# A change to a kernel

A Trainium2 kernel in Tile for eight cores. Each change is traced through the code before it is run; then its result is given, and at the end why.

## The inputs

From the reference program:

~~~python
kernel_name = 'mk_seq_preln_d1_jaxref_r4_a699bd'
~~~

The reference program's inputs, by name, type and shape, before any split over the cores:

~~~text
L0_attn_x: bfloat16 [8, 1024, 256]
L0_attn_w_qkva: bfloat16 [768, 256]
L0_attn_gamma: bfloat16 [256]
L0_ffn_router_w: bfloat16 [256, 8]
L0_ffn_w0_kernel: bfloat16 [8, 256, 1368]
L0_ffn_w1_kernel: bfloat16 [8, 256, 1368]
L0_ffn_wo_kernel: bfloat16 [8, 1368, 256]
~~~

## The kernel

This version passes the check below. Parts that the changes do not touch are left out, as marked.

~~~python
from contextlib import ExitStack
import concourse.bass as bass
import concourse.tile as tile
from concourse import mybir
from concourse.libnrt import (
    PhysicalAddress,
    get_dma_mask_from_physical,
    logical_to_physical_core_id,
)
F32 = mybir.dt.float32
F16 = mybir.dt.float16
BF16 = mybir.dt.bfloat16
# ... lines 13 to 16 left out
ACTF = mybir.ActivationFunctionType
ET = mybir.EngineType
X = mybir.AxisListType.X
T = 1024
D = 256
H = 1368
E = 8
C = 256
KT = T // 128
HC = 11
LN_EPS = 1e-5
# ... lines 28 to 31 left out
def kernel(tc, ins, outs):
    nc = tc.nc
    x_d = ins["L0_attn_x"]
    wq_d = ins["L0_attn_w_qkva"]
    gm_d = ins["L0_attn_gamma"]
    rw_d = ins["L0_ffn_router_w"]
    w0_d = ins["L0_ffn_w0_kernel"]
    w1_d = ins["L0_ffn_w1_kernel"]
    wo_d = ins["L0_ffn_wo_kernel"]
    out = outs[0]
    with (
# ... lines 43 to 48 stand in the diff
        xr = x_d[0].rearrange("(k p) d -> p k d", p=128)
        for q in range(4):
            eng = nc.sync if q % 2 == 0 else nc.scalar
            eng.dma_start(out=xs[:, 2 * q : 2 * q + 2, :], in_=xr[:, 2 * q : 2 * q + 2, :])
        wq = bp.tile([128, 6, D], BF16, name="wq")
        nc.sync.dma_start(out=wq[:], in_=wq_d[:, :].rearrange("(c p) d -> p c d", p=128))
        gm = cp.tile([128, 2], F32, name="gm")
        nc.gpsimd.dma_start(out=gm[:], in_=gm_d[:].rearrange("(p j) -> p j", j=2))
        rwb = cp.tile([128, 2, E], BF16, name="rwb")
        nc.scalar.dma_start(out=rwb[:], in_=rw_d[:, :].rearrange("(p j) e -> p j e", j=2))
        w0s, w1s, wos = [], [], []
        def load_expert(e):
            w0 = wp.tile([128, 2, H], BF16, name="w0")
            w1 = wp.tile([128, 2, H], BF16, name="w1")
            wo = wp.tile([128, HC, D], BF16, name="wo")
# ... lines 64 to 70 left out
            w0s.append(w0)
            w1s.append(w1)
            wos.append(wo)
        xn = bp.tile([128, T, 2], BF16, name="xn")
        x1td = bp.tile([128, KT, D], F32, name="x1td")
        accd = tc.dram_tile([T + 256, D], F32, name="accd")
        mv = cp.tile([128, KT, 2], F32, name="mv")
        mv2 = cp.tile([128, KT, 2], F32, name="mv2")
        rstd = cp.tile([128, KT], F32, name="rstd")
        lg = cp.tile([128, KT, E], F32, name="lg")
        oh = cp.tile([128, 2, KT, E], BF16, name="oh")
        mx = cp.tile([128, KT, 8], F32, name="mx")
        ix = cp.tile([128, KT, 8], U32, name="ix")
        ec = cp.tile([128, 2, KT], F32, name="ec")
# ... lines 85 to 95 stand in the diff
            one = cp.tile([128, 1], F32, name="one")
            nc.vector.memset(one[:], 1.0)
            dummy = cp.tile([128, 4], F32, name="dummy")
            nc.scalar.activation(dummy[:, 0:1], one[:], ACTF.Sigmoid)
            mhalf = cp.tile([128, KT], F32, name="mhalf")
            nc.vector.memset(mhalf[:], -0.5)
            ones256 = cp.tile([128, 128], BF16, name="ones256")
            nc.vector.memset(ones256[:], 1.0 / D)
            onesb = cp.tile([128, 128], BF16, name="onesb")
            nc.vector.memset(onesb[:], 1.0)
# ... lines 106 to 108 left out
            idb = ib[:, 0, 0:128]
            nc.gpsimd.memset(idb, 0.0)
            nc.gpsimd.affine_select(
                out=idb, in_=idb, compare_op=ALU.not_equal, fill=1.0, base=0,
                pattern=[[-1, 128]], channel_multiplier=1,
# ... lines 114 to 116 left out
            nc.vector.tensor_copy(idf, idb)
            trif = cp.tile([128, 128], F32, name="trif")
            nc.gpsimd.memset(trif[:], 1.0)
            nc.gpsimd.affine_select(
                out=trif[:], in_=trif[:], compare_op=ALU.is_gt, fill=0.0, base=0,
                pattern=[[1, 128]], channel_multiplier=-1,
            )
            io8 = cp.tile([128, E], F32, name="io8")
            nc.gpsimd.iota(io8[:], pattern=[[1, E]], base=0, channel_multiplier=0, allow_small_or_imprecise_dtypes=True)
            tok2 = cp.tile([128, 2 * KT], F16, name="tok2")
            nc.gpsimd.iota(tok2[:], pattern=[[0, 2], [128, KT]], base=0, channel_multiplier=1, allow_small_or_imprecise_dtypes=True)
            dum = cp.tile([128, 24], F32, name="dum")
            nc.gpsimd.iota(dum[:], pattern=[[0, 8], [128, 3]], base=T, channel_multiplier=1, allow_small_or_imprecise_dtypes=True)
            def warm_up(n, tag):
                pw_ = pp.tile([128, 512], F32, name="pwarm", tag=tag, bufs=4)
                for i in range(n):
                    nc.tensor.matmul(pw_[:], lhsT=warm[:, 0:128], rhs=warm[:], start=True, stop=True)
            warm_up(8, "att")
            h = ap_.tile([128, KT, D], F32, name="h")
# ... lines 136 to 138 left out
            def stats1(k):
                st = cp.tile([128, 6], F32, name=f"st{k}")
                nc.vector.bn_stats(out=st[:], in_=xs[:, k, :])
                return lambda: nc.vector.bn_aggr(out=mv[:, k, :], in_=st[:])
            def scale1(f):
                ks = slice(f * 4, f * 4 + 4)
                nc.vector.tensor_scalar(vfl[:, ks], mv[:, ks, 1], LN_EPS, 1e-24 / D, ALU.add, ALU.mult)
                nc.vector.tensor_tensor(vfl[:, ks], vfl[:, ks], mv[:, ks, 1], ALU.max)
                nc.gpsimd.tensor_tensor(r1[:, ks], vfl[:, ks], mhalf[:, 0:4], ALU.pow)
            def norm1(f):
                ks = slice(f * 4, f * 4 + 4)
# ... lines 150 to 152 left out
                if f == 0:
                    nc.gpsimd.tensor_scalar(
                        h[:, 3, :], xs[:, 3, :], mv[:, 3, 0:1], r1[:, 3:4], ALU.subtract, ALU.mult
                    )
                for k in range(f * 4, f * 4 + on_dve):
                    nc.vector.tensor_scalar(
                        h[:, k, :], xs[:, k, :], mv[:, k, 0:1], r1[:, k : k + 1], ALU.subtract, ALU.mult
                    )
                for k in range(f * 4 + 2, f * 4 + 4) if f == 1 else ():
                    nc.scalar.activation(
                        h[:, k, :], xs[:, k, :], ACTF.Identity, bias=nmr[:, k : k + 1], scale=r1[:, k : k + 1]
                    )
            hhi = ap_.tile([128, 2, T], BF16, name="hhi")
            hlo = ap_.tile([128, 2, T], BF16, name="hlo")
            def turn(f, j):
                ph = pp.tile([128, 512], F32, name="ph", tag="tp", bufs=4)
                for kk in range(4):
                    nc.tensor.transpose(ph[:, kk * 128 : (kk + 1) * 128], h[:, f * 4 + kk, j::2], idf)
                return ph
            def split(f, j, ph):
                sl = slice(f * 512, (f + 1) * 512)
                nc.scalar.activation(hhi[:, j, sl], ph[:], ACTF.Copy, scale=gm[:, j : j + 1])
                nc.vector.scalar_tensor_tensor(
                    hlo[:, j, sl], ph[:], gm[:, j : j + 1], hhi[:, j, sl], ALU.mult, ALU.subtract
# ... lines 177 to 182 left out
            wT = ap_.tile([128, 2, 3 * D], BF16, name="wT")
            for j in range(2):
                pw = pp.tile([128, 3 * D], BF16, name="pw", tag="tp", bufs=4)
                for c in range(6):
                    nc.tensor.transpose(pw[:, c * 128 : (c + 1) * 128], wq[:, c, j::2], idb)
                nc.scalar.copy(wT[:, j, :], pw[:])
            warm_up(4, "att")
            norm1(0)
            aggs.append(stats1(7))
# ... lines 192 to 197 left out
            load_expert(0)
            trib = cp.tile([128, 128], BF16, name="trib")
            nc.gpsimd.tensor_copy(trib[:], trif[:])
            io16 = cp.tile([128, 136], F16, name="io16")
            nc.gpsimd.iota(io16[:], pattern=[[16, 136]], base=0, channel_multiplier=0, allow_small_or_imprecise_dtypes=True)
            io128 = cp.tile([128, 24], F16, name="io128")
            nc.gpsimd.iota(io128[:], pattern=[[128, 24]], base=0, channel_multiplier=0, allow_small_or_imprecise_dtypes=True)
            nio = cp.tile([128, 128], F16, name="nio")
            nc.gpsimd.iota(nio[:], pattern=[[-1, 128]], base=0, channel_multiplier=0, allow_small_or_imprecise_dtypes=True)
# ... lines 207 to 212 stand in the diff
                load_expert(e)
            norm1(1)
            def proj(f, s, jj):
                sl = slice(f * 512, (f + 1) * 512)
                ps = pp.tile([128, 512], F32, name="pj", tag="att", bufs=4)
                n = 0
                for src in (hhi, hlo):
                    for j in range(2):
                        nc.tensor.matmul(
                            ps[:], lhsT=wT[:, j, s * D + jj : (s + 1) * D : 2], rhs=src[:, j, sl],
# ... lines 223 to 225 left out
                return ps
            def gate_(pa):
                a = ap2.tile([128, 512], F32, name="a")
                nc.scalar.activation(a[:], pa[:], ACTF.Sigmoid)
                return a
            ys = [[None, None], [None, None]]
            def scan(f, jj, a, pkv):
                y = ap2.tile([128, 512], F32, name=f"y{jj}")
                nc.vector.tensor_tensor_scan(
                    y[:], a[:], pkv[:], 0.0 if f == 0 else ys[0][jj][:, 511:512], ALU.mult, ALU.add
# ... lines 236 to 238 left out
            def outp(f, jj, pq):
                nc.vector.tensor_tensor(qys[f][:, jj, :], ys[f][jj][:], pq[:], ALU.mult)
            xT = ap_.tile([128, 2, T], BF16, name="xT")
            def turn_x(f):
                px = pp.tile([128, 2, 512], BF16, name="px", tag="tp", bufs=4)
                for kk in range(4):
                    for j in range(2):
                        nc.tensor.transpose(px[:, j, kk * 128 : (kk + 1) * 128], xs[:, f * 4 + kk, j::2], idb)
                nc.scalar.copy(xT[:, :, f * 512 : (f + 1) * 512], px[:])
            pa0, k0 = [pp.tile([128, 512], F32, name="pj", tag="att", bufs=4) for _ in range(2)]
            for n, (src, j) in enumerate(((hhi, 0), (hhi, 1), (hlo, 0), (hlo, 1))):
                for ps, sx in ((pa0, 2), (k0, 1)):
                    nc.tensor.matmul(
                        ps[:], lhsT=wT[:, j, sx * D : (sx + 1) * D : 2], rhs=src[:, j, 0:512], start=(n == 0), stop=(n == 3),
# ... lines 253 to 269 left out
            prw = pp.tile([128, E], F32, name="prw", tag="tp", bufs=4)
            for j in range(2):
                nc.tensor.matmul(prw[:], lhsT=ones256[:], rhs=rwb[:, j, :], start=(j == 0), stop=(j == 1))
            rwc = cp.tile([128, 2, E], F32, name="rwc")
            nc.vector.tensor_tensor(rwc[:], rwb[:], prw[:].unsqueeze(1).to_broadcast([128, 2, E]), ALU.subtract)
            rwh = cp.tile([128, 2, E], BF16, name="rwh")
            nc.vector.tensor_copy(rwh[:], rwc[:])
            rwl = cp.tile([128, 2, E], BF16, name="rwl")
            nc.vector.tensor_tensor(rwl[:], rwc[:], rwh[:], ALU.subtract)
# ... lines 279 to 285 left out
            def x_part(k):
                pt = pp.tile([128, 272], F32, name="pt", tag="tp", bufs=4)
                ts = slice(k * 128, (k + 1) * 128)
                for j in range(2):
                    nc.tensor.matmul(
                        pt[:, j * 128 : j * 128 + 136], lhsT=xT[:, j, ts], rhs=ib[:, j, :], start=(j == 0), stop=False, skip_group_check=True
                    )
                for j in range(2):
                    nc.tensor.matmul(
                        pt[:, 128:136], lhsT=xT[:, j, ts], rhs=rwl[:, j, :], start=False, stop=False, skip_group_check=True
                    )
                return pt
            def y_part(k, j, pt):
                f, kk = divmod(k, 4)
                nc.tensor.matmul(
                    pt[:, j * 128 : j * 128 + 136], lhsT=qys[f][:, j, kk * 128 : (kk + 1) * 128], rhs=iff[:, j, :],
                    start=False, stop=(j == 1), skip_group_check=True,
                )
            sums = cp.tile([128, 2, KT], F32, name="sums")
            nmean = cp.tile([128, KT], F32, name="nmean")
            def keep_x1(k, pt):
                nc.scalar.activation(
                    x1td[:, k, :].rearrange("t (p j) -> t j p", j=2),
                    pt[:, 0:272].rearrange("t (j b) -> t j b", j=2)[:, :, 0:128],
                    ACTF.Copy, accum_out=sums[:, 0, k : k + 1],
# ... lines 311 to 325 stand in the diff
                nc.vector.tensor_copy(ec[:, :, ks], ix[:, ks, 0:2].rearrange("p k c -> p c k"))
                nc.vector.tensor_tensor(
                    oh[:, :, ks, :],
                    ec[:, :, ks].unsqueeze(3).to_broadcast([128, 2, 4, E]),
                    io8[:].unsqueeze(1).unsqueeze(1).to_broadcast([128, 2, 4, E]),
                    ALU.is_equal,
                )
            def count(f):
                ks = slice(f * 4, f * 4 + 4)
                if f == 0:
                    nc.tensor.matmul(
                        pc[:].rearrange("p c k e -> p (c k e)"), lhsT=seven[:], rhs=onesb[:], start=True, stop=False, skip_group_check=True
                    )
                nc.tensor.matmul(pc[:, :, ks, :], lhsT=trib[:], rhs=oh[:, :, ks, :], start=False, stop=False, skip_group_check=True)
                for dk in range(1, 4):
                    nc.tensor.matmul(
                        pc[:, :, f * 4 + dk : f * 4 + 4, :], lhsT=onesb[:], rhs=oh[:, :, f * 4 : f * 4 + 4 - dk, :],
                        start=False, stop=(f == 1 and dk == 3), skip_group_check=True,
                    )
                if f == 0:
                    for k in range(4):
                        nc.tensor.matmul(
                            pc[:, :, 4:8, :], lhsT=onesb[:],
                            rhs=oh[:, :, k : k + 1, :].to_broadcast([128, 2, 4, E]),
                            start=False, stop=False, skip_group_check=True,
# ... lines 351 to 383 stand in the diff
                y_part(k, 0, pt)
# ... lines 385 to 397 stand in the diff
            outp(1, 1, pq1)
            count(0)
            pn = pp.tile([128, E], F32, name="pn", tag="att", bufs=4)
            for k in range(4):
                nc.tensor.matmul(pn[:], lhsT=onesb[:], rhs=oh[:, 0, k, :], start=(k == 0), stop=False)
            pts = [x_part(k) for k in range(4, 8)]
# ... lines 404 to 428 stand in the diff
            nc.vector.tensor_tensor(pos[:, 0], pc[:, 0], oh[:, 0], ALU.mult)
            nc.vector.tensor_tensor(
# ... lines 431 to 508 stand in the diff
                    oh1[:, sl, :], nio[:].unsqueeze(1).to_broadcast([128, 2, 128]),
                    l128[:, sl].unsqueeze(2).to_broadcast([128, 2, 128]), ALU.is_equal,
                )
            def slot_cols(half, c):
                sl = slice(8 * half, 8 * half + 8)
                if c == 2:
                    nc.vector.tensor_tensor(
                        o24[:, sl, 2, :], io128[:].unsqueeze(1).to_broadcast([128, 8, 24]),
                        h128[:, sl].unsqueeze(2).to_broadcast([128, 8, 24]), ALU.is_equal,
                    )
                else:
                    val = (tok2[:], gf)[c]
# ... lines 521 to 568 stand in the diff
                        start=(c == 0), stop=(c == HC - 1),
                    )
# ... lines 571 to 592 stand in the diff
            def cmb(e, hf, k):
                nc.tensor.matmul(
# ... lines 595 to 652 stand in the diff
                base = arm.logical - rank
                phys = lambda r: logical_to_physical_core_id(base + r, arm.node_id_4, trn_type="TRN2")
                if rank == 0:
                    def own(eng, a, b):
                        eng.dma_start(
                            out=out[0, a * 128 : b * 128, :].rearrange("(u p) d -> p u d", p=128), in_=mine[:, a:b, :]
                        )
                    own(nc.sync, 0, 2)
                    own(nc.scalar, 2, 4)
                    inc = sum(bin(get_dma_mask_from_physical(phys(r), phys(0))).count("1") for r in range(1, 8))
                    cc.wait_entry_barrier(synchronizes=[every[:]])
                    for k in range(KT):
                        cc.wait_inc(cc.sems[k], inc, acquire=[every[:, k]])
                        eng = nc.sync if k % 2 == 0 else nc.scalar
                        eng.dma_start(
# ... lines 668 to 672 left out
                else:
                    pa = PhysicalAddress.from_phys(phys(0), node_id=arm.node_id_4)
                    for k in range(KT):
                        cc.remote_dma(
                            every[:, k, rank, :], mine[:, k, :], remote_sem=cc.sems[k], pid=pa.pnc, routing_id=pa.rid,
                            dma_engine_mask=get_dma_mask_from_physical(phys(rank), phys(0)),
                        )
~~~

## The check

Each version is built for the chip and then run in the instruction-level simulator with its race detector on. The run must end, and the outputs must be finite and agree with the reference within bounds. A version can fail by a data race, a semaphore race, a deadlock, NaN or inf, wrong values, a read of memory that it has not written, or a refusal by the build. The simulator fills memory that was never written with NaN and refuses most reads of bytes that still belong to an earlier tile. Tile gives a tile its slot at its first write; tiles of one tag take their slots in the order in which the code first writes them, while other ready work may be reordered; a deadlock over slots is found when the kernel is built.

## Change 1, to the kernel above

~~~diff
--- before.py
+++ after.py
@@ -43,6 +43,7 @@
         tc.sbuf_pool(name="const", bufs=1) as cp,
         tc.sbuf_pool(name="wts", bufs=5) as wp,
         tc.sbuf_pool(name="big", bufs=1) as bp,
+        tc.psum_pool(name="ps", bufs=1) as pp,
         ExitStack() as ctx,
     ):
         xs = bp.tile([128, KT, D], BF16, name="xs")
@@ -85,11 +86,11 @@
         idx = cp.tile([128, E, 16], U16, name="idx")
         tg = cp.tile([128, 3, 24], F32, name="tg")
         sidx = cp.tile([128, 24], U32, name="sidx")
+        region = ExitStack()
+        region.enter_context(tc.manual_schedule(engines={ET.PE, ET.Activation, ET.DVE, ET.Pool}))
         with (
             tc.sbuf_pool(name="att", bufs=1) as ap_,
             tc.sbuf_pool(name="att2", bufs=2) as ap2,
-            tc.psum_pool(name="pa", bufs=1) as pp,
-            tc.manual_schedule(engines={ET.PE, ET.Activation, ET.DVE, ET.Pool}),
         ):
             warm = cp.tile([128, 512], BF16, name="warm")
             nc.vector.memset(warm[:], 0.0)
@@ -207,6 +208,9 @@
             nc.gpsimd.tensor_scalar(nio[:], nio[:], 7.5, None, ALU.add)
             zero = cp.tile([128, D], F32, name="zero")
             nc.gpsimd.memset(zero[:], 0.0)
+            sio = cp.tile([128, C], F16, name="sio")
+            nc.gpsimd.iota(sio[:], pattern=[[1, C]], base=0, channel_multiplier=0, allow_small_or_imprecise_dtypes=True)
+            nc.gpsimd.tensor_scalar(sio[:], sio[:], -7.5, None, ALU.add)
             io1k = cp.tile([128, T], F16, name="io1k")
             nc.gpsimd.iota(io1k[:], pattern=[[1, T]], base=0, channel_multiplier=0, allow_small_or_imprecise_dtypes=True)
             for e in range(1, E):
@@ -311,15 +315,10 @@
                 )
                 nc.gpsimd.tensor_scalar(nmean[:, k : k + 1], sums[:, 0, k : k + 1], -1.0 / D, None, ALU.mult)
             def spread(k):
-                junk = ap2.tile([128, D], BF16, name="junk")
+                junk = cp.tile([128, D], BF16, name="junk", bufs=2)
                 nc.scalar.activation(
                     junk[:], x1td[:, k, :], ACTF.Square, bias=nmean[:, k : k + 1], accum_out=sums[:, 1, k : k + 1]
                 )
-            def top2(k, pt):
-                nc.vector.max(out=mx[:, k, :], in_=pt[:, 128:136])
-                def index():
-                    nc.vector.max_index(out=ix[:, k, :], in_max=mx[:, k, :], in_values=pt[:, 128:136])
-                return index
             pc = pp.tile([128, 2, KT, E], F32, name="pc", tag="att", bufs=4)
             def choose(f):
                 ks = slice(f * 4, f * 4 + 4)
@@ -351,33 +350,31 @@
                         )
             var = cp.tile([128, KT], F32, name="var")
             nm2 = cp.tile([128, KT], F32, name="nm2")
-            def scale2(f):
-                ks = slice(f * 4, f * 4 + 4)
-                nc.gpsimd.tensor_scalar(var[:, ks], sums[:, 1, ks], 1.0 / D, LN_EPS, ALU.mult, ALU.add)
-                nc.gpsimd.tensor_tensor(rstd[:, ks], var[:, ks], mhalf[:, 0:4], ALU.pow)
-                nc.gpsimd.tensor_tensor(nm2[:, ks], nmean[:, ks], rstd[:, ks], ALU.mult)
-            def norm2(f, engines):
-                xnt = ap2.tile([128, 4, D], BF16, name="xnt")
-                pxn = pp.tile([128, 2, 512], BF16, name="pxn", tag="tp", bufs=4)
-                for kk in range(4):
-                    k = f * 4 + kk
-                    eng = engines[kk]
-                    if eng is nc.scalar:
-                        nc.scalar.activation(
-                            xnt[:, kk, :], x1td[:, k, :], ACTF.Identity, bias=nm2[:, k : k + 1], scale=rstd[:, k : k + 1]
-                        )
-                    else:
-                        eng.tensor_scalar(
-                            xnt[:, kk, :], x1td[:, k, :], rstd[:, k : k + 1], nm2[:, k : k + 1], ALU.mult, ALU.add
-                        )
+            xnt = cp.tile([128, KT, D], BF16, name="xnt")
+            def norm2(k, eng):
+                if eng is nc.scalar:
+                    nc.scalar.activation(
+                        xnt[:, k, :], x1td[:, k, :], ACTF.Identity, bias=nm2[:, k : k + 1], scale=rstd[:, k : k + 1]
+                    )
+                else:
+                    eng.tensor_scalar(
+                        xnt[:, k, :], x1td[:, k, :], rstd[:, k : k + 1], nm2[:, k : k + 1], ALU.mult, ALU.add
+                    )
+            def turn_xn(f):
+                pxn = pp.tile([128, 2, 512], BF16, name="pxn", tag="att", bufs=4)
                 for kk in range(4):
                     for j in range(2):
-                        nc.tensor.transpose(pxn[:, j, kk * 128 : (kk + 1) * 128], xnt[:, kk, j::2], idb)
+                        nc.tensor.transpose(pxn[:, j, kk * 128 : (kk + 1) * 128], xnt[:, f * 4 + kk, j::2], idb)
                 return pxn
             def keep_xn(f, pxn, a, b):
                 nc.scalar.copy(
                     xn[:, f * 512 + a : f * 512 + b, :].rearrange("p t j -> p j t"), pxn[:, :, a:b]
                 )
+            def top2(ks, pts):
+                for i, k in enumerate(ks):
+                    nc.vector.max(out=mx[:, k, :], in_=pts[i][:, 128:136])
+                for i, k in enumerate(ks):
+                    nc.vector.max_index(out=ix[:, k, :], in_max=mx[:, k, :], in_values=pts[i][:, 128:136])
             pts = []
             for k in range(4):
                 pt = x_part(k)
@@ -385,13 +382,15 @@
                 y_part(k, 1, pt)
                 pts.append(pt)
             pq0 = proj(1, 0, 0)
+            top2(range(4), pts)
             for k in range(4):
-                top2(k, pts[k])()
                 nc.vector.tensor_copy(lg[:, k, :], pts[k][:, 128:136])
                 keep_x1(k, pts[k])
             for k in range(4):
                 spread(k)
-            scale2(0)
+            nc.gpsimd.tensor_scalar(var[:, 0:4], sums[:, 1, 0:4], 1.0 / D, LN_EPS, ALU.mult, ALU.add)
+            nc.gpsimd.tensor_tensor(rstd[:, 0:4], var[:, 0:4], mhalf[:, 0:4], ALU.pow)
+            nc.gpsimd.tensor_tensor(nm2[:, 0:4], nmean[:, 0:4], rstd[:, 0:4], ALU.mult)
             choose(0)
             outp(1, 0, pq0)
             pq1 = proj(1, 0, 1)
@@ -404,25 +403,29 @@
             for j in range(2):
                 for k in range(4, 8):
                     y_part(k, j, pts[k - 4])
-            pxn0 = norm2(0, [nc.vector] * 4)
+            for k in range(4):
+                norm2(k, nc.vector)
             for k in range(4, 8):
-                g = top2(k, pts[k - 4])
-                g()
+                keep_x1(k, pts[k - 4])
+            spread(4)
+            spread(5)
+            top2(range(4, 8), pts)
+            choose(1)
+            for k in range(4, 8):
                 nc.vector.tensor_copy(lg[:, k, :], pts[k - 4][:, 128:136])
-            keep_x1(4, pts[0])
-            keep_x1(5, pts[1])
-            spread(4)
-            keep_x1(6, pts[2])
-            spread(5)
-            keep_x1(7, pts[3])
-            spread(6)
-            spread(7)
-            scale2(1)
-            keep_xn(0, pxn0, 0, 512)
-            choose(1)
+            warm_up(2, "att")
+            pxn0 = turn_xn(0)
             for k in range(4, 8):
                 nc.tensor.matmul(pn[:], lhsT=onesb[:], rhs=oh[:, 0, k, :], start=False, stop=(k == KT - 1))
             count(1)
+            for k in (6, 7):
+                st2 = cp.tile([128, 6], F32, name=f"st2_{k}")
+                nc.vector.bn_stats(out=st2[:], in_=x1td[:, k, :])
+                nc.vector.bn_aggr(out=mv2[:, k, :], in_=st2[:])
+            nc.gpsimd.tensor_scalar(var[:, 4:6], sums[:, 1, 4:6], 1.0 / D, LN_EPS, ALU.mult, ALU.add)
+            nc.gpsimd.tensor_scalar(var[:, 6:8], mv2[:, 6:8, 1], LN_EPS, None, ALU.add)
+            nc.gpsimd.tensor_tensor(rstd[:, 4:8], var[:, 4:8], mhalf[:, 0:4], ALU.pow)
+            nc.gpsimd.tensor_tensor(nm2[:, 4:8], nmean[:, 4:8], rstd[:, 4:8], ALU.mult)
             cnt = cp.tile([128, E], F32, name="cnt")
             nc.vector.tensor_scalar(cnt[:], pn[:], float(C), None, ALU.min)
             pos = cp.tile([128, 2, KT, E], F32, name="pos")
@@ -431,78 +434,109 @@
                 pos[:, 1], pc[:, 1], cnt[:].unsqueeze(1).to_broadcast([128, KT, E]), ALU.add
             )
             nc.vector.tensor_tensor(pos[:, 1], pos[:, 1], oh[:, 1], ALU.mult)
-            pcs = cp.tile([128, 2 * KT], F32, name="pcs")
-            nc.vector.tensor_reduce(
-                out=pcs[:], in_=pos[:].rearrange("p c k e -> p (c k) e"), axis=X, op=ALU.add
-            )
-            pxn1 = norm2(1, [nc.scalar] * 3 + [nc.gpsimd])
-            keep_xn(1, pxn1, 0, 256)
-            keep_xn(1, pxn1, 256, 512)
+            v0 = cp.tile([128, KT], F32, name="v0")
+            nc.vector.tensor_tensor(v0[:], pos[:, 0, :, 0], pos[:, 1, :, 0], ALU.add)
+            pick = cp.tile([128, KT, C], BF16, name="pick")
+            def picks(k):
+                nc.vector.tensor_scalar(pick[:, k, :], sio[:], v0[:, k : k + 1], None, ALU.is_equal)
+            psx = [pp.tile([128, C], F32, name=f"psx{j}", tag="tp", bufs=4) for j in range(2)]
+            def sel(k, j):
+                nc.tensor.matmul(
+                    psx[j][:], lhsT=xnt[:, k, j::2], rhs=pick[:, k, :], start=(k == 0), stop=(k == KT - 1)
+                )
+            warm_up(2, "att")
+            for k in range(4):
+                picks(k)
+                sel(k, 0)
+                sel(k, 1)
+            nc.scalar.activation(dummy[:, 2:3], one[:], ACTF.Exp)
+            keep_xn(0, pxn0, 0, 256)
+            keep_xn(0, pxn0, 256, 512)
+            norm2(4, nc.scalar)
+            norm2(5, nc.scalar)
+            norm2(6, nc.gpsimd)
+            norm2(7, nc.vector)
+            for k in range(4, 8):
+                picks(k)
+            for j in range(2):
+                for k in range(4, 8):
+                    sel(k, j)
+            x0 = cp.tile([128, 2, C], BF16, name="x0")
+            for j in range(2):
+                nc.vector.tensor_copy(x0[:, j, :], psx[j][:])
+            ex = cp.tile([128, KT, E], F32, name="ex")
+            nc.gpsimd.tensor_tensor(ex[:], lg[:], mx[:, :, 0:1].to_broadcast([128, KT, E]), ALU.subtract)
+            d12 = cp.tile([128, KT], F32, name="d12")
+            nc.gpsimd.tensor_tensor(d12[:], mx[:, :, 1], mx[:, :, 0], ALU.subtract)
+            nc.gpsimd.tensor_tensor(d12[:], d12[:], rstd[:], ALU.mult)
+            nc.gpsimd.tensor_tensor(ex[:], ex[:], rstd[:].unsqueeze(2).to_broadcast([128, KT, E]), ALU.mult)
+            nc.scalar.activation(d12[:], d12[:], ACTF.Exp)
+            nc.scalar.activation(ex[:], ex[:], ACTF.Exp)
+            nc.scalar.activation(dummy[:, 1:2], ex[:, 0, 0:1], ACTF.Gelu_apprx_tanh)
             B16 = 1.5 * 2 ** 27
-            t16 = cp.tile([128, 2 * KT], F32, name="t16")
-            nc.vector.tensor_scalar(t16[:], pcs[:], float(C) - 7.5, B16, ALU.min, ALU.add)
-            pcl = cp.tile([128, 2 * KT], F32, name="pcl")
-            nc.vector.tensor_scalar(pcl[:], pcs[:], float(C) - 7.5, None, ALU.min)
+            B128 = 1.5 * 2 ** 30
+            NT = 2 * KT
+            pcs = cp.tile([128, NT], F32, name="pcs")
+            pcl = cp.tile([128, NT], F32, name="pcl")
+            t16 = cp.tile([128, NT], F32, name="t16")
+            ec272 = cp.tile([128, NT], F32, name="ec272")
+            m16 = cp.tile([128, NT], F16, name="m16")
+            l16 = cp.tile([128, NT], F16, name="l16")
+            ol = cp.tile([128, NT, 16], F16, name="ol")
+            olr = cp.tile([128, NT, 8, 16], F16, name="olr")
+            t128 = cp.tile([128, NT], F32, name="t128")
+            ec3 = cp.tile([128, NT], F32, name="ec3")
+            h128 = cp.tile([128, NT], F16, name="h128")
+            l128 = cp.tile([128, NT], F16, name="l128")
+            es = cp.tile([128, KT], F32, name="es")
+            gate = cp.tile([128, 2, KT], F32, name="gate")
+            o24 = cp.tile([128, NT, 3, 24], F16, name="o24")
+            oh1 = cp.tile([128, NT, 128], F16, name="oh1")
+            gf = gate[:].rearrange("p c k -> p (c k)")
             ecf = ec[:].rearrange("p c k -> p (c k)")
-            ec272 = cp.tile([128, 2 * KT], F32, name="ec272")
-            nc.vector.tensor_scalar(ec272[:], ecf, 272.0, None, ALU.mult)
-            m16 = cp.tile([128, 2 * KT], F16, name="m16")
-            nc.vector.scalar_tensor_tensor(m16[:], t16[:], -B16, ec272[:], ALU.add, ALU.add)
-            l16 = cp.tile([128, 2 * KT], F16, name="l16")
-            nc.vector.scalar_tensor_tensor(l16[:], t16[:], -B16, pcl[:], ALU.add, ALU.subtract)
             def cmp_one_hot(out_ap, iota_ap, val, n):
                 nc.vector.tensor_tensor(
-                    out_ap, iota_ap.unsqueeze(1).to_broadcast([128, 2 * KT, n]),
-                    val[:].unsqueeze(2).to_broadcast([128, 2 * KT, n]), ALU.is_equal,
-                )
-            def times(out_ap, in_ap, val, n):
+                    out_ap, iota_ap.unsqueeze(1).to_broadcast([128, NT, n]),
+                    val[:].unsqueeze(2).to_broadcast([128, NT, n]), ALU.is_equal,
+                )
+            def small1():
+                nc.vector.tensor_reduce(
+                    out=pcs[:], in_=pos[:].rearrange("p c k e -> p (c k) e"), axis=X, op=ALU.add
+                )
+                nc.vector.tensor_scalar(ec272[:], ecf, 272.0, None, ALU.mult)
+                nc.vector.tensor_scalar(t16[:], pcs[:], float(C) - 7.5, B16, ALU.min, ALU.add)
+                nc.vector.tensor_scalar(pcl[:], pcs[:], float(C) - 7.5, None, ALU.min)
+                nc.vector.tensor_scalar(ec3[:], ecf, 384.0, None, ALU.mult)
+                nc.vector.tensor_scalar(t128[:], pcl[:], -56.0, B128, ALU.add, ALU.add)
+                nc.vector.scalar_tensor_tensor(l16[:], t16[:], -B16, pcl[:], ALU.add, ALU.subtract)
+                nc.vector.scalar_tensor_tensor(m16[:], t16[:], -B16, ec272[:], ALU.add, ALU.add)
+            def table1():
+                cmp_one_hot(ol[:], nio[:, 0:16], l16, 16)
+            oms = {}
+            def table2(e, n):
+                oms[e] = cp.tile([128, NT, 17 * n], F16, name=f"om{e}")
+                cmp_one_hot(oms[e][:], io16[:, 17 * e : 17 * (e + n)], m16, 17 * n)
+            def table3():
                 nc.vector.tensor_tensor(
-                    out_ap, in_ap, val.unsqueeze(2).to_broadcast([128, 2 * KT, n]), ALU.mult
-                )
-            ol = cp.tile([128, 2 * KT, 16], F16, name="ol")
-            cmp_one_hot(ol[:], nio[:, 0:16], l16, 16)
-            om0 = cp.tile([128, 2 * KT, 34], F16, name="om0")
-            cmp_one_hot(om0[:], io16[:, 0:34], m16, 34)
-            times(ol[:], ol[:], tok2[:], 16)
-            olr = cp.tile([128, 2 * KT, 8, 16], F16, name="olr")
-            nc.vector.tensor_copy(olr[:], ol[:].unsqueeze(2).to_broadcast([128, 2 * KT, 8, 16]))
-            pidx = pp.tile([128, 34], F32, name="pidx", tag="att", bufs=4)
-            for i in range(2 * KT):
-                nc.tensor.matmul(
-                    pidx[:], lhsT=olr[:, i].rearrange("p a b -> p (a b)"), rhs=om0[:, i, :], start=(i == 0), stop=(i == 2 * KT - 1)
-                )
-            B128 = 1.5 * 2 ** 30
-            t128 = cp.tile([128, 2 * KT], F32, name="t128")
-            nc.vector.tensor_scalar(t128[:], pcl[:], -56.0, B128, ALU.add, ALU.add)
-            ec3 = cp.tile([128, 2 * KT], F32, name="ec3")
-            nc.vector.tensor_scalar(ec3[:], ecf, 384.0, None, ALU.mult)
-            nc.vector.tensor_scalar(
-                idx[:, 0:2, :], pidx[:].rearrange("p (e c) -> p e c", c=17)[:, :, 0:16], 2.0, None, ALU.mult
-            )
-            warm_up(10, "att")
-            om1 = cp.tile([128, 2 * KT, 102], F16, name="om1")
-            cmp_one_hot(om1[:], io16[:, 34:136], m16, 102)
-            ex = cp.tile([128, KT, E], F32, name="ex")
-            nc.vector.tensor_tensor(ex[:], lg[:], mx[:, :, 0:1].to_broadcast([128, KT, E]), ALU.subtract)
-            nc.vector.tensor_tensor(ex[:], ex[:], rstd[:].unsqueeze(2).to_broadcast([128, KT, E]), ALU.mult)
-            nc.scalar.activation(ex[:], ex[:], ACTF.Exp)
-            d12 = cp.tile([128, KT], F32, name="d12")
-            nc.vector.tensor_tensor(d12[:], mx[:, :, 1], mx[:, :, 0], ALU.subtract)
-            nc.vector.tensor_tensor(d12[:], d12[:], rstd[:], ALU.mult)
-            nc.scalar.activation(d12[:], d12[:], ACTF.Exp)
-            nc.scalar.activation(dummy[:, 1:2], d12[:, 0:1], ACTF.Gelu_apprx_tanh)
-            h128 = cp.tile([128, 2 * KT], F16, name="h128")
-            nc.vector.scalar_tensor_tensor(h128[:], t128[:], -B128, ec3[:], ALU.add, ALU.add)
-            l128 = cp.tile([128, 2 * KT], F16, name="l128")
-            nc.vector.scalar_tensor_tensor(l128[:], t128[:], -B128, pcl[:], ALU.add, ALU.subtract)
-            es = cp.tile([128, KT], F32, name="es")
-            nc.vector.tensor_reduce(out=es[:], in_=ex[:], axis=X, op=ALU.add)
-            gate = cp.tile([128, 2, KT], F32, name="gate")
-            nc.vector.reciprocal(gate[:, 0, :], es[:])
-            nc.vector.tensor_tensor(gate[:, 1, :], d12[:], gate[:, 0, :], ALU.mult)
-            o24 = cp.tile([128, 2 * KT, 3, 24], F16, name="o24")
-            oh1 = cp.tile([128, 2 * KT, 128], F16, name="oh1")
-            gf = gate[:].rearrange("p c k -> p (c k)")
+                    ol[:], ol[:], tok2[:].unsqueeze(2).to_broadcast([128, NT, 16]), ALU.mult
+                )
+            def table4():
+                nc.vector.tensor_copy(olr[:], ol[:].unsqueeze(2).to_broadcast([128, NT, 8, 16]))
+            def table5(e, n):
+                pidx = pp.tile([128, 17 * n], F32, name="pidx", tag="tp", bufs=4)
+                for i in range(NT):
+                    nc.tensor.matmul(
+                        pidx[:], lhsT=olr[:, i].rearrange("p a b -> p (a b)"), rhs=oms[e][:, i, :], start=(i == 0), stop=(i == NT - 1)
+                    )
+                nc.vector.tensor_scalar(
+                    idx[:, e : e + n, :], pidx[:].rearrange("p (e c) -> p e c", c=17)[:, :, 0:16], 2.0, None, ALU.mult
+                )
+            def small2():
+                nc.vector.tensor_reduce(out=es[:], in_=ex[:], axis=X, op=ALU.add)
+                nc.vector.scalar_tensor_tensor(h128[:], t128[:], -B128, ec3[:], ALU.add, ALU.add)
+                nc.vector.scalar_tensor_tensor(l128[:], t128[:], -B128, pcl[:], ALU.add, ALU.subtract)
+                nc.vector.reciprocal(gate[:, 0, :], es[:])
+                nc.vector.tensor_tensor(gate[:, 1, :], d12[:], gate[:, 0, :], ALU.mult)
             def token_rows(i):
                 sl = slice(2 * i, 2 * i + 2)
                 nc.vector.tensor_tensor(
@@ -521,48 +555,68 @@
                     nc.vector.tensor_tensor(
                         o24[:, sl, c, :], o24[:, sl, 2, :], val[:, sl].unsqueeze(2).to_broadcast([128, 8, 24]), ALU.mult
                     )
-            for i in range(3):
-                token_rows(i)
-            later = [lambda i=i: token_rows(i) for i in range(3, 8)]
-            later += [lambda f=f, c=c: slot_cols(f, c) for c in (2, 0, 1) for f in range(2)]
-            nc.scalar.dma_start(out=accd[0:T, :].rearrange("(k p) d -> p k d", p=128), in_=x1td[:])
-            nc.scalar.dma_start(out=accd[T : T + 256, :].rearrange("(u p) d -> p u d", u=2), in_=zero[:].unsqueeze(1).to_broadcast([128, 2, D]))
+            def slot_table():
+                ptg = pp.tile([128, 3, 24], F32, name="ptg", tag="tp", bufs=4)
+                for i in range(NT):
+                    nc.tensor.matmul(ptg[:], lhsT=oh1[:, i], rhs=o24[:, i], start=(i == 0), stop=(i == NT - 1))
+                nc.vector.tensor_copy(tg[:], ptg[:])
+                tmp = cp.tile([128, 24], F32, name="tmp")
+                nc.vector.scalar_tensor_tensor(tmp[:], tg[:, 2], -1.0, dum[:], ALU.add, ALU.mult)
+                nc.vector.tensor_tensor(sidx[:], tg[:, 0], tmp[:], ALU.subtract)
+            small1()
+            table1()
         bp2 = ctx.enter_context(tc.sbuf_pool(name="big2", bufs=1))
         every = bp2.tile([128, KT, 8, D], BF16, name="every")
         mine = bp2.tile([128, KT, D], BF16, name="mine")
-        with (
-            tc.sbuf_pool(name="moe", bufs=2) as mp,
-            tc.psum_pool(name="pm", bufs=1) as pp,
-        ):
-            NS = 7
-            xgs = {}
-            def gather(e):
+        with tc.sbuf_pool(name="moe", bufs=2) as mp:
+            NS = E - 1
+            xgs = {0: [x0[:, j, :] for j in range(2)]}
+            def gather(e, used):
                 xg = mp.tile([128, 512, 2], BF16, name="xg", bufs=2)
                 nc.gpsimd.indirect_copy(xg[:], xn[:], idx[:, e : e + 2, :].rearrange("p e c -> p (e c)"), True)
-                for u in range(2):
-                    xgs[e + u] = xg[:, u * C : (u + 1) * C, :]
-            gather(0)
-            hids, eos_, combs = {}, {}, {}
-            eot = {}
+                for ee in used:
+                    xgs[ee] = [xg[:, (ee - e) * C : (ee - e + 1) * C, j] for j in range(2)]
+            hids, eos_, combs, eot = {}, {}, {}, {}
+            last = []
             def w01(e, c):
                 n = chunk_rows(c)
                 if c == 0:
                     hids[e] = mp.tile([128, HC, C], BF16, name="hid")
-                ab = pp.tile([128, 2, C], F32, name="ab", tag="ab", bufs=4)
-                for w, wt in enumerate((w0s[e], w1s[e])):
-                    for j in range(2):
-                        nc.tensor.matmul(
-                            ab[0:n, w, :], lhsT=wt[:, j, c * 128 : c * 128 + n], rhs=xgs[e][:, :, j],
-                            start=(w == 0 and j == 0), stop=(j == 1), skip_group_check=True,
-                        )
+                ab = pp.tile([128, 2, C], F32, name="ab", tag="att", bufs=4)
+                order = [(j, w) for j in range(2) for w in range(2)] if e == 0 else [(j, w) for w in range(2) for j in range(2)]
+                for i, (j, w) in enumerate(order):
+                    nc.tensor.matmul(
+                        ab[0:n, w, :], lhsT=(w0s, w1s)[w][e][:, j, c * 128 : c * 128 + n], rhs=xgs[e][j],
+                        start=(i == 0), stop=(j == 1), skip_group_check=True,
+                    )
                 g = mp.tile([128, C], BF16, name="g", bufs=3)
                 nc.scalar.activation(g[0:n], ab[0:n, 0, :], ACTF.Gelu_apprx_tanh)
                 nc.vector.tensor_tensor(hids[e][0:n, c, :], g[0:n], ab[0:n, 1, :], ALU.mult)
+            def scatter(e):
+                new = []
+                for hf in range(2):
+                    col = 3 * e + hf
+                    sc = nc.gpsimd.indirect_dma_start(
+                        out=accd[:, :], out_offset=bass.IndirectOffsetOnAxis(ap=sidx[:, col : col + 1], axis=0),
+                        in_=eos_[e][:, hf, :], in_offset=None, compute_op=ALU.add,
+                    )
+                    new.append(sc)
+                tc.declare_no_dep(
+                    new[1].ins, new[0].ins, reason="slots of one expert are distinct tokens, empty ones distinct spare rows"
+                )
+                after(new[0], last)
+                last[:] = new
+            def after(ins, earlier):
+                for p in earlier:
+                    tc.add_manual_dep(
+                        ins.ins, p.ins.name, mybir.DependencyInfo(mybir.DependencyClass.Sync, mybir.DependencyReason.DATA),
+                        reason="sums in memory",
+                    )
             def wo_(e, c):
                 n = chunk_rows(c)
                 if c == 0:
-                    eot[e] = [pp.tile([128, D], F32, name="eo", tag="eo", bufs=4) for _ in range(2)]
-                    eos_[e] = mp.tile([128, 2, D], F32 if e < NS else BF16, name="eos" if e < NS else "eosb")
+                    eot[e] = [pp.tile([128, D], F32, name="eo", tag="tp", bufs=4) for _ in range(2)]
+                    eos_[e] = mp.tile([128, 2, D], F32 if e < NS else BF16, name="eos" if e < NS else "eosb", bufs=2 if e < NS else 1)
                 for hf in range(2):
                     nc.tensor.matmul(
                         eot[e][hf][:], lhsT=hids[e][0:n, c, hf * 128 : (hf + 1) * 128], rhs=wos[e][0:n, c, :],
@@ -571,22 +625,21 @@
                 if c == HC - 1:
                     for hf in range(2):
                         col = 3 * e + hf
-                        if e == E - 1 and hf == 1:
+                        if e == 0:
+                            nc.scalar.copy(eos_[e][:, hf, :], eot[e][hf][:])
+                        elif e == E - 1 and hf == 1:
                             nc.vector.tensor_scalar(eos_[e][:, hf, :], eot[e][hf][:], tg[:, 1, col : col + 1], None, ALU.mult)
                         else:
                             nc.scalar.activation(eos_[e][:, hf, :], eot[e][hf][:], ACTF.Copy, scale=tg[:, 1, col : col + 1])
-                        if e < NS:
-                            sc = nc.gpsimd.indirect_dma_start(
-                                out=accd[:, :], out_offset=bass.IndirectOffsetOnAxis(ap=sidx[:, col : col + 1], axis=0),
-                                in_=eos_[e][:, hf, :], in_offset=None, compute_op=ALU.add,
-                            )
-                            if hf == 0:
-                                first = sc
-                            else:
-                                tc.declare_no_dep(sc.ins, first.ins, reason="slots of one expert are distinct tokens, empty ones distinct spare rows")
+                    if 0 < e < NS:
+                        scatter(e)
+            def first_scatter():
+                for hf in range(2):
+                    nc.gpsimd.tensor_scalar(eos_[0][:, hf, :], eos_[0][:, hf, :], tg[:, 1, hf : hf + 1], None, ALU.mult)
+                scatter(0)
             def make_comb(e, u):
                 if u == 0:
-                    combs[e] = mp.tile([128, 2, T], BF16, name="comb")
+                    combs[e] = mp.tile([128, 2, T], BF16, name="comb", bufs=1)
                 nc.vector.tensor_scalar(
                     combs[e][:, u, :], io1k[:], tg[:, 0, 3 * e + u : 3 * e + u + 1], None, ALU.is_equal
                 )
@@ -595,58 +648,57 @@
                     acc[k // 2][:, k % 2, :], lhsT=combs[e][:, hf, k * 128 : (k + 1) * 128], rhs=eos_[e][:, hf, :],
                     start=(hf == 0 and k % 2 == 0), stop=(hf == 1), skip_group_check=True,
                 )
-            LAG = 3
-            with tc.manual_schedule(engines={ET.PE, ET.DVE}):
-                for g in range(E * HC + LAG):
-                    e, c = divmod(g, HC)
-                    if e < E:
-                        w01(e, c)
-                    if g >= LAG:
-                        wo_(*divmod(g - LAG, HC))
-                    if e == 0 and c == 3:
-                        pidx1 = pp.tile([128, 102], F32, name="pidx1", tag="eo", bufs=4)
-                        for i in range(2 * KT):
-                            nc.tensor.matmul(
-                                pidx1[:], lhsT=olr[:, i].rearrange("p a b -> p (a b)"), rhs=om1[:, i, :],
-                                start=(i == 0), stop=(i == 2 * KT - 1),
-                            )
-                        nc.vector.tensor_scalar(
-                            idx[:, 2:8, :], pidx1[:].rearrange("p (e c) -> p e c", c=17)[:, :, 0:16], 2.0, None, ALU.mult
-                        )
-                        gather(2)
-                    if later:
-                        later.pop(0)()
-                        if not later:
-                            ptg = pp.tile([128, 3, 24], F32, name="ptg", tag="eo", bufs=4)
-                            for i in range(2 * KT):
-                                nc.tensor.matmul(ptg[:], lhsT=oh1[:, i], rhs=o24[:, i], start=(i == 0), stop=(i == 2 * KT - 1))
-                            nc.vector.tensor_copy(tg[:], ptg[:])
-                            tmp = cp.tile([128, 24], F32, name="tmp")
-                            nc.vector.scalar_tensor_tensor(tmp[:], tg[:, 2], -1.0, dum[:], ALU.add, ALU.mult)
-                            nc.vector.tensor_tensor(sidx[:], tg[:, 0], tmp[:], ALU.subtract)
-                    if e in (1, 3) and c == 5:
-                        gather(e + 3)
-                    if e == 5 and c in (4, 7):
-                        make_comb(E - 1, c // 7)
-                acc = [pp.tile([128, 2, D], F32, name=f"acc{i}", tag="ab", bufs=4) for i in range(4)]
-                for k in range(4):
-                    cmb(E - 1, 0, k)
-                for k in range(4):
-                    cmb(E - 1, 1, k)
-                for k in range(4, KT):
-                    for hf in range(2):
-                        cmb(E - 1, hf, k)
+            def xn_rest():
+                pxn1 = turn_xn(1)
+                keep_xn(1, pxn1, 0, 256)
+                keep_xn(1, pxn1, 256, 512)
+                nc.scalar.dma_start(out=accd[0:T, :].rearrange("(k p) d -> p k d", p=128), in_=x1td[:])
+                nc.scalar.dma_start(
+                    out=accd[T : T + 256, :].rearrange("(u p) d -> p u d", u=2), in_=zero[:].unsqueeze(1).to_broadcast([128, 2, D])
+                )
+            jobs = {0: [lambda: table2(1, 2)], 1: [table3, xn_rest], 2: [table4], 3: [lambda: table5(1, 2), lambda: gather(1, (1, 2))]}
+            step = 4
+            for job in (
+                [small2]
+                + [lambda i=i: token_rows(i) for i in range(8)]
+                + [lambda f=f, c=c: slot_cols(f, c) for c in (2, 0, 1) for f in range(2)]
+                + [slot_table, first_scatter]
+                + [lambda: table2(3, 2), lambda: table5(3, 2), lambda: gather(3, (3, 4))]
+                + [lambda: table2(5, 3), lambda: table5(5, 3)]
+            ):
+                jobs[step] = [job]
+                step += 1
+            jobs[3 * HC + 4] = [lambda: gather(5, (5,))]
+            jobs[5 * HC + 4] = [lambda: gather(6, (6, 7))]
+            jobs[6 * HC + 4] = [lambda: make_comb(E - 1, 0)]
+            jobs[6 * HC + 7] = [lambda: make_comb(E - 1, 1)]
+            nwo = 0
+            for g in range(E * HC + 3):
+                e, c = divmod(g, HC)
+                if e < E:
+                    w01(e, c)
+                while nwo <= g - (6 if e == 0 else 3):
+                    wo_(*divmod(nwo, HC))
+                    nwo += 1
+                for job in jobs.get(g, ()):
+                    job()
+            acc = [pp.tile([128, 2, D], F32, name=f"acc{i}", tag="att", bufs=4) for i in range(4)]
+            for k in range(KT):
+                for hf in range(2):
+                    cmb(E - 1, hf, k)
             back = bp2.tile([128, 4, 2 * D], F32, name="back")
             for i in range(4):
-                nc.sync.dma_start(
+                ld = nc.sync.dma_start(
                     out=back[:, i, :].rearrange("p (u d) -> p u d", u=2),
                     in_=accd[i * 256 : i * 256 + 256, :].rearrange("(u p) d -> p u d", p=128),
                 )
+                after(ld, last)
             for i in range(4):
                 for u in range(2):
                     nc.vector.tensor_tensor(
                         mine[:, 2 * i + u, :], acc[i][:, u, :], back[:, i, u * D : (u + 1) * D], ALU.add
                     )
+        region.close()
         with tc.collective(replica_groups=[list(range(8))], shared_outs=[every[:]], sems=KT) as cc:
             for arm in tc.SwitchCoreId([ET.Pool, ET.SP, ET.Activation], n=256):
                 rank = arm.logical % 8
~~~

### Trace

1. Hunks in order.
   - PSUM pool `ps` now spans the kernel. `manual_schedule` for PE, Activation, DVE and Pool is entered through `region` and closed just before the collective.
   - New `sio` (F16, 256 wide). `junk` moves to `cp` with two buffers. `top2` takes lists.
   - `norm2` is per tile, into `xnt` in `cp`. `turn_xn` uses tag `att`. Tiles 6 and 7 get their variance by `bn_stats` into `mv2`.
   - `v0`, `pick`, `psx0/1` (tag `tp`) and `x0` replace the gather of expert 0. `ex` and `d12` arithmetic goes to Pool.
   - The tables become functions, most of them run from `jobs`. `oms` has keys 1, 3 and 5. `ab`/`acc` use `att`; `eo`/`pidx`/`ptg` use `tp`.
   - `comb` and `eosb` drop to one buffer. `scatter` and `after` add manual dependencies. `first_scatter` scales late.

2. PSUM size. The printed tags are `att` and `tp`, four buffers each, which is 8 banks. The largest tiles, `pxn` (2·512·2 bytes) and `ab` (2·256·4), are 2048 bytes each. They fit one bank.

3. SBUF, in bytes per partition.
   - `wp`: (5472+5472+5632)·5 = 82880. `bp`: 4096+3072+4096+8192 = 19456.
   - `big2`: 32768+4096+8192 = 45056. `moe`: xg 4096, hid 11264, g 1536, eos 4096, eosb 1024, comb 4096 = 26112.
   - `cp`: early state about 1950; constants with `ib`, `idf`, `warm` about 4200; `st`, iotas, `zero`, `sio`, `io1k` about 4700; router tiles, `sums`, `junk`, `xnt` about 5500; `pos`, `pick`, `st2` about 4740; `x0`, `ex`, `d12` 1312; the table group (olr 4096, oh1 4096, o24 2304, om 1088+1088+1632, the rest) about 15500. Sum about 37900.
   - Total about 211400 against about 208 KiB (the Trainium skill's SBUF figure). The margin is about 1.5 KiB, and some `cp` tiles stand in left-out lines, so this stays a residual risk. The `att` pools are closed before `big2` opens and do not add. Relative to before, `cp` grows by 10848−544 and `moe` shrinks by 5120.

4. Does `v0` select the right slots? `nio` is 7.5−i and `small1` clips at `C - 7.5`, so positions are coded as p−7.5. `sio` is i−7.5, up to 247.5, exact in F16. A token without expert 0 has v0 = 0, which equals no half-integer. A position of 256 or more gives at least 248.5 and matches nothing. The second choice adds `cnt` once, as `pos[:,1]` does. The selection agrees with the tables, on the reading that the unseen `seven` supplies −7.5.

5. Is the layout of `x0` right? `sel` computes `xnt[:,k,j::2]`ᵀ·`pick`, giving [128 features of parity j, 256 slots]. `turn_xn` transposes the same `j::2` slice into `xn[:, t, j]`. `xgs[0][j]` is therefore the same operand. Empty slots are now zero, and their gate is zero. `psx0` and `psx1` are separate banks, each with start at k=0 and stop at k=7, so interleaving does not clear bits.

6. Flags in `w01` for e=0: order (0,0),(0,1),(1,0),(1,1) over (j,w). The first clears the bank. (0,1) meets clear bits in columns 256..511 and overwrites. The j=1 matmuls add. For `acc`, k=0 hf=0 starts; k=1 hf=0 has no start and meets clear bits. Both hold.

7. Normalisation. `var[:,6:8]` reads `mv2[:,6:8,1]`, written by `bn_aggr` for k=6,7. `sums[:,1,4:6]` comes from `spread(4)` and `spread(5)`. `nmean` comes from `keep_x1` for all four. `rstd[:,4:8]` precedes `norm2(4..7)` and the Pool multiply of `ex`. `lg` 4..7 is written before `ex`. Pool operands here are all SBUF. Nothing is unwritten.

8. Can program order deadlock on `att`? Take strict rotation: pq0 a, pq1 b, pc c, pn d, pwarm a, pxn0 b, pwarm c, ab0 d. The second pwarm waits for the `pos` reads of `pc` on DVE, which precede `picks` and need only `count(1)`, already issued on PE. ab2 waits for `keep_xn(0)`, ahead of it on Activation. pxn1 at g=1 waits only for older tiles. `acc0..3` wait for the last `ab` tiles, read by g=87. No cycle.

9. The same for `tp`: psx0 s0, psx1 s1, pidx(1) s2 at g=3, eo0 s3/s0 at g=6, eo1 s1/s2 at g=14, ptg s3 at g=19, pidx(3) s0 at g=22, eo2 s1/s2 at g=25, pidx(5) s3 at g=25. eo0 is evacuated at g=13: at g=11 the bound is 8, at g=13 it is 10. eo1 is evacuated at g=24, before eo2 needs its slots. psx is released by the `x0` copies before g=0. It closes without a cycle.

10. Jobs. The list has 1+8+6+2+3+2 = 22 entries, steps 4..25; later keys are 37, 59, 70, 73, so nothing is overwritten. `tg` is written at g=19, before `first_scatter` (20) and eos of expert 1 (24). Gathers: (1,2) at 3, used from g=11; (3,4) at 23, used from 33; 5 at 37 reuses the first `xg`, whose last reader is g=32; (6,7) at 59 reuses the second, last read at g=54. idx 5..7 is ready at 25. `gather(6)` reads `6:8`, within bounds. `io16` slices 17:51, 51:85 and 85:136 match 272·e.

11. `xn` is read by `gather(1)` at g=3. Its second half is written by `xn_rest` at g=1, from `xnt` 4..7. The last expert finishes: the loop ends at g=90 with bound 87.

12. Scatters. `declare_no_dep` removes only the pair inside one expert. Is `new[1]` ordered after both DMAs of the previous expert? `after(new[0], last)` makes Pool wait for both, and `new[1]` follows on Pool under the manual order. Semaphore waits happen on the issuing sequencer, as the Trainium skill's DMA page says, so the wait covers `new[1]`. Expert 0 comes after the `accd` fills by the tracked write. Each `back` load gets `after(ld, last)`, covering both final scatters.

13. `eos` has two buffers. Expert 2 writes at g=35 and waits for scatter 0, issued at g=20, which depends on nothing later. The `load_expert` queues are unseen; loads 5..7 already waited for a slot released only after the earlier manual region, so Activation and Pool gain no new blocking there.

14. Weighing: no printed fault was found. The riskiest new access is `x0` as the moving operand for expert 0, closed by `sio` minus 7.5 and the `psx` copies before `w01`. The remaining doubt is the SBUF margin, then scheduler order. The forecast is that it will pass.

Verdict before the run: it passes the check (chance of passing: 77 in 100).

### Result

The version passed the check.

## Why change 1 passed

A near version deadlocked:

~~~text
concourse.bass_interp.DeadlockException: Deadlock detected!
Tile pwarm_602 (needed by I-603, InstMatmult from kernel.py::134) is waiting for a slot of tag 'tp' of pool 'ps' (bufs=4); all of that tag's slots are held by pt_548, pt_553, pt_558, pt_563.
Tile w0_309 (needed by I-312, InstDMACopy from kernel.py::68) is waiting for a slot of tag 'w0' (without tag= or offset=, a tile's tag is its name) of pool 'wts' (bufs=5); all of that tag's slots are held by w0_256, w0_281, w0_288, w0_295, w0_302.
[cut]
~~~

From that version to this one:

~~~diff
--- before.py
+++ after.py
@@ -412,5 +412,7 @@
             top2(range(4, 8), pts)
             choose(1)
-            warm_up(2, "tp")
+            for k in range(4, 8):
+                nc.vector.tensor_copy(lg[:, k, :], pts[k - 4][:, 128:136])
+            warm_up(2, "att")
             pxn0 = turn_xn(0)
             for k in range(4, 8):
@@ -443,5 +445,5 @@
                     psx[j][:], lhsT=xnt[:, k, j::2], rhs=pick[:, k, :], start=(k == 0), stop=(k == KT - 1)
                 )
-            warm_up(2, "tp")
+            warm_up(2, "att")
             for k in range(4):
                 picks(k)
@@ -460,6 +462,4 @@
                 for k in range(4, 8):
                     sel(k, j)
-            for k in range(4, 8):
-                nc.vector.tensor_copy(lg[:, k, :], pts[k - 4][:, 128:136])
             x0 = cp.tile([128, 2, C], BF16, name="x0")
             for j in range(2):
~~~

The easiest place to break is the hand-over of the four `tp` banks. `pts = [x_part(k) for k in range(4, 8)]` fills all four slots, and each slot is held until its last reader has run. Here those readers are `keep_x1`, `top2` and the `lg` copies, and all stand before the next tile of that tag. The copies follow `choose(1)`, both `warm_up(2, "att")` calls avoid the tag, and `psx` is the next `tp` tile.

The near version called `warm_up(2, "tp")` with the `lg` copies still to come, after the `sel` loops. Its message shows pwarm_602 waiting for `tp`, all slots held by pt_548, pt_553, pt_558 and pt_563. The DVE order reaches those copies only after `cnt`. `cnt` reads `pn`, whose closing matmuls stand behind the warm-up on PE. PE waits for DVE and DVE for PE. The w0_309 line is likely a consequence.

The deciding rule is slot lifetime to the last reader, under the program order that `manual_schedule` fixes. The message gives the slots and the code gives the order. Which of the two edits suffices alone was not run.

On `att`, the readers of `pq0` and `pq1` precede the first warm-up, and `pc` and `pn` need only PE work issued before the second.

On a chip. No chip run of this version is shown, and a pass in the simulator leaves that open.

The trace in hindsight. Steps 8 and 9 carried the forecast, but incompletely. Step 9 starts at "psx0 s0, psx1 s1" without showing how those slots come free. The `pts` tiles 4 to 7 hold all four until the `lg` copies, the very place where the near version died.

Step 8 is false in "ab2 waits for `keep_xn(0)`". `xn_rest` runs at g=1, so `pxn1` takes slot b under the step's own rotation and ab2 takes c. Step 8 is also false in "need only `count(1)`": `cnt` needs the `pn` matmuls too, which precede it on PE. Neither changes the outcome.

Step 3 rested partly on left-out tiles, step 4 on `seven` and step 13 on unseen queues. The pass settles that space fits, the values agree and the build finds no deadlock.

To carry over. When PSUM tiles fill every slot of a tag under a manual schedule, find each tile's last reader. Check that no engine must pass a new tile of that tag before that reader can run.
